# A change to a kernel

A Trainium2 kernel in raw Bass. Each change is traced through the code before it is run; then its result is given, and at the end why.

## The inputs

From the reference program:

~~~python
kernel_name = 'mk_gnn_resnorm_d2_gnn_r32_375d34'
~~~

The reference program's inputs, by name, type and shape:

~~~text
x: float32 [3125, 256]
src: int32 [53125]
dst: int32 [53125]
edge_weight: float32 [53125]
L0_gnn_W_self: float32 [3, 256, 256]
L0_gnn_W_neigh: float32 [3, 256, 256]
L0_gnn_bias: float32 [3, 256]
~~~

## The kernel

This version passes the check below. Parts that the changes do not touch are left out, as marked.

~~~python
from contextlib import ExitStack
import concourse.bass as bass
from concourse import mybir
ALU = mybir.AluOpType
ACT = mybir.ActivationFunctionType
AX = mybir.AxisListType
F32 = mybir.dt.float32
F16 = mybir.dt.float16
I32 = mybir.dt.int32
N = 3125
D = 256
E = 53125
LAYERS = 3
NP = 125
NT = N // NP
G5 = 5
NG = N // G5
GT = NG // NT
WIN = 128
ROWS = E // NP
KT = D // 128
LO = 2048.0
CHUNKS = (8, 8, 9)
BANKS = ((4, 4), (4, 4), (4, 4, 1))
NC_ROW = G5 * len(CHUNKS)
NB_TILE = sum(len(b) for b in BANKS)
NB_ROW = G5 * NB_TILE
GW = 52
EPS = 1e-5
MAGIC = 12582912.0
HI_MAX = 60000.0
SLOTS = 3
def before(v, period, slots):
    if v >= slots:
        return v - slots
    last = (period - 1) - ((period - 1 - v) % slots)
    return last - period
def after(engine, sem, count):
    if isinstance(count, int) and count <= 0:
        return
    engine.wait_ge(sem, count)
class Steps:
    def __init__(self, engine, sem):
        self.engine, self.sem, self.base, self.start, self.k = engine, sem, 0, 0, 0
    def row(self, j, per):
        self.start, self.k = self.base + per * j, 0
    def end_rows(self, per):
        assert self.k == per, (self.k, per)
        self.base += G5 * per
        self.start, self.k = self.base, 0
    def __call__(self, instruction):
        instruction.then_inc(self.sem, 1)
        self.k += 1
        self.engine.wait_ge(self.sem, self.start + self.k)
    def done(self):
        self.base += self.k
        self.start, self.k = self.base, 0
def build(nc, x, pairs, dst, heads, ew, w_self, w_neigh, bias, bias_cols, out, feat_t):
    with ExitStack() as ctx:
        def sb(name, shape, dt):
            return ctx.enter_context(nc.sbuf_tensor(name, shape, dt))
        def ps(name, shape):
            return ctx.enter_context(nc.psum_tensor(name, shape, F32))
        def sem(name):
            return ctx.enter_context(nc.semaphore(name))
        counts_mem = sb("counts", [NP, NT * G5 * NG + 1], F16)
        counts = counts_mem[:, 0:NT * G5 * NG].rearrange("p (a g) -> p a g", g=NG)
        messages = sb("messages", [NP, NT, 2 * D], F16)
        hot_mem = sb("hot", [128, 4 * NP * 9], F16)
        hot = hot_mem[:, :].rearrange("p (r s n) -> p r s n", r=2, s=2)
        early = sb("early", [128, NP * 9 + 2 * NG + 1], F16)
        feat_in = sb("feat_in", [128, SLOTS, D], F32)
        feat_out = sb("feat_out", [128, SLOTS, D], F32)
        wn = sb("wn", [128, KT, D], F32)
        ws = sb("ws", [128, KT, D], F32)
        ident = sb("ident", [128, 128], F32)
        bias_t = sb("bias_t", [128, LAYERS, KT], F32)
        win_w = sb("win_w", [NP, WIN], F32)
        win_s = sb("win_s", [NP, WIN], F32)
        win_j = sb("win_j", [NP, WIN], F32)
        rest = sb("rest", [NP, 2, D], F32)
        degree = sb("degree", [NP, NT], F32)
        inv_deg = sb("inv_deg", [NP, NT], F32)
        square = sb("square", [NP, D], F32)
        squares = sb("squares", [NP, D], F32)
        small = sb("small", [NP, 64], F32)
        ramp9 = early[:, 0:NP * 9].rearrange("p (v n) -> p v n", n=9)
        key_src = early[:, NP * 9:NP * 9 + NG]
        key_dst = early[:, NP * 9 + NG:NP * 9 + 2 * NG]
        late = early[:, :].bitcast(F32)
        w1 = late[:, 0:KT * D].rearrange("p (k n) -> p k n", k=KT)
        bias_row = late[0:NP, KT * D:KT * D + D]
        ramp_d = late[:, 768:768 + D]
        slot_no = late[0:GW, 1024:1024 + WIN]
        tmp, tmp_i = counts_mem[:, :].bitcast(F32), counts_mem[:, :].bitcast(I32)
        def area(base, k, n, view=tmp):
            return view[:, base:base + k * n].rearrange("p (k n) -> p k n", k=k)
        rows_a, rows_b = tmp_i[:, 0:ROWS], tmp_i[:, 512:512 + ROWS]
        heads_i, heads_f = tmp_i[:, 1024:1024 + ROWS], tmp[:, 1536:1536 + ROWS]
# ... lines 100 to 119 left out
        agg = [ps(f"agg{q}", [128, 512]) for q in range(3)]
        own = [ps(f"own{q}", [128, 512]) for q in range(2)]
        turn = [ps(f"turn{q}", [128, 512]) for q in range(2)]
        mix = ps("mix", [128, 512])
# ... lines 124 to 133 left out
        dve_step, keys_ok, keys_turned, act_step = sem("dve_step"), sem("keys_ok"), sem("keys_turned"), sem("act_step")
        keys_kept = sem("keys_kept")
        hot_ok, summed, kept = sem("hot_ok"), sem("summed"), sem("kept")
        xt_kept, feat_read = sem("xt_kept"), sem("feat_read")
        msg_ok, hi_ok, rest_ok, lo_ok = sem("msg_ok"), sem("hi_ok"), sem("rest_ok"), sem("lo_ok")
        range_seen = sem("range_seen")
        agg_ok, h_ok = sem("agg_ok"), sem("h_ok")
        h_turned, ht_kept = sem("h_turned"), sem("ht_kept")
        late_ok, edges_ok, edges_turned, factor_ok, scattered, w1_ok = (
            sem("late_ok"), sem("edges_ok"), sem("edges_turned"), sem("factor_ok"), sem("scattered"), sem("w1_ok"))
        xb_ok, var_ok, root_ok, mixed, out_ok = (
            sem("xb_ok"), sem("var_ok"), sem("root_ok"), sem("mixed"), sem("out_ok"))
        var2_ok, root2_ok, res_ok = sem("var2_ok"), sem("root2_ok"), sem("res_ok")
        x_tiles = x.rearrange("(t p j) f -> t p j f", t=G5, p=NP)
        out_tiles = out.rearrange("(t p j) f -> t p j f", t=G5, p=NP)
        self_w = w_self.rearrange("l (k p) n -> l p k n", p=128)
        neigh_w = w_neigh.rearrange("l (k p) n -> l p k n", p=128)
        def in_slot(q):
            return feat_in[:, q, 0:KT * NP].rearrange("p (k n) -> p k n", k=KT)
        def out_slot(q):
            return feat_out[:, q, 0:KT * NP].rearrange("p (k n) -> p k n", k=KT)
        per_row = [len([b for b in range(G5) if b % SLOTS == q]) for q in range(SLOTS)]
        def nth(n, j, b):
            if b < 0:
                j, b = j - 1, b + G5
            return per_row[b % SLOTS] * (G5 * n + j) + b // SLOTS + 1
        def rows(engine, body):
            body(0)
            with engine.Fori(1, G5) as j:
                body(j)
        block = ctx.enter_context(nc.Block())
        @block.sync
        def _(sp):
            sp.dma_start(heads_i, heads.rearrange("(a r) -> a r", a=1).broadcast_to([NP, ROWS])
                         ).then_inc(heads_in, 16)
            sp.dma_start(bias_t[:, :, :], bias_cols).then_inc(bias_in, 16)
            sp.dma_start(wn[:, :, :], neigh_w[0]).then_inc(wn_in, 16)
            sp.dma_start(ws[:, :, :], self_w[0]).then_inc(ws_in, 16)
            def load_x(j):
                for b in range(G5):
                    after(sp, feat_read, G5 * j + before(b, G5, SLOTS) + 1)
                    sp.dma_start(feat_in[0:NP, b % SLOTS, :], x_tiles[b, :, j, :]
                                 ).then_inc(feat_loaded[b % SLOTS], 16)
            for j in range(G5):
                load_x(j)
            def load_features(layer, n, fresh):
                def load(j):
                    if fresh:
                        for q in range(SLOTS):
                            sp.wait_ge(feat_stored[q], 16 * per_row[q] * (G5 * layer + j + 1))
                    for b in range(G5):
                        sp.wait_ge(feat_read, NT * n + G5 * j + before(b, G5, SLOTS) + 1)
                        sp.dma_start(feat_in[:, b % SLOTS, 0:KT * NP], feat_t[layer, G5 * j + b]
                                     ).then_inc(feat_loaded[b % SLOTS], 16)
                        if n == 5:
                            if j == 0 and b < SLOTS:
                                sp.wait_ge(feat_stored[b], 16 * per_row[b] * G5 * LAYERS)
                            after(sp, h_ok, 2 * NT + G5 * j + before(b, G5, SLOTS) + 1)
                            sp.dma_start(feat_out[0:NP, b % SLOTS, :], x_tiles[b, :, j, :]
                                         ).then_inc(x_loaded[b % SLOTS], 16)
                for j in range(G5):
                    load(j)
            for layer in range(LAYERS):
                if layer:
                    load_features(layer, 2 * layer, True)
                    sp.wait_ge(feat_read, 2 * NT * layer)
                    sp.dma_start(ws[:, :, :], self_w[layer]).then_inc(ws_in, 16)
                load_features(layer, 2 * layer + 1, layer == 0)
                if layer + 1 < LAYERS:
                    sp.wait_ge(feat_read if layer else msg_ok, NT * (2 * layer + 1))
                    sp.dma_start(wn[:, :, :], neigh_w[layer + 1]).then_inc(wn_in, 16)
        @block.gpsimd
        def _(pool):
            nc.gpsimd.memset(ident[:, :], 0.0).then_inc(pool_step, 1)
            nc.gpsimd.iota(thr_i, pattern=[[NG, 5]], base=0, channel_multiplier=G5).then_inc(constants, 1)
# ... lines 209 to 227 left out
            nc.gpsimd.indirect_dma_start(
                out=win_w[:, :], out_offset=None, in_=ew.rearrange("(n a) -> n a", a=1),
                in_offset=bass.IndirectOffsetOnAxis(ap=start_i[:, 0:1], axis=0),
                bounds_check=E, oob_is_err=False).then_inc(win_w_in, 16)
            def see_range(layer):
                def row(j):
                    for b in range(G5):
                        at = 2 * (NT * layer + G5 * j + b)
                        pool.wait_ge(hi_ok, NT * layer + G5 * j + b + 1)
                        pool.wait_ge(range_seen, at + 2)
                        tile = messages[:, G5 * j + b, 0:D]
                        nc.gpsimd.tensor_tensor(square[:, :], tile, tile, ALU.mult).then_inc(range_seen, 1)
                        pool.wait_ge(range_seen, at + 3)
                        nc.gpsimd.tensor_tensor(squares[:, :], squares[:, :], square[:, :], ALU.add
                                                ).then_inc(range_seen, 1)
                rows(pool, row)
            see_range(0)
            pool.wait_ge(hot_ok, NC_ROW * G5)
            nc.gpsimd.iota(slot_no, pattern=[[1, WIN]], base=1, channel_multiplier=0,
                           allow_small_or_imprecise_dtypes=True).then_inc(late_ok, 1)
            nc.gpsimd.iota(ramp_d, pattern=[[1, D]], base=0, channel_multiplier=0,
                           allow_small_or_imprecise_dtypes=True).then_inc(late_ok, 1)
            pool.dma_start(bias_row, bias[LAYERS - 1:LAYERS, :].broadcast_to([NP, D])).then_inc(bias_row_in, 16)
            see_range(1)
            see_range(2)
            pool.wait_ge(bias_row_in, 16)
            def store_out(j, b):
                j, b = (j - 1, b + G5) if b < 0 else (j, b)
                pool.wait_ge(res_ok, G5 * j + b + 1)
                pool.dma_start(out_tiles[b, :, j, :], res_sb[:, b % 2, :]).then_inc(out_stored[b % 2], 16)
            def add_bias(j):
                for b in range(G5):
                    q = b % SLOTS
                    pool.wait_ge(x_loaded[q], 16 * nth(0, j, b))
                    nc.gpsimd.tensor_tensor(feat_out[0:NP, q, :], feat_out[0:NP, q, :], bias_row,
                                            ALU.add).then_inc(xb_ok, 1)
                    if not (isinstance(j, int) and b == 0):
                        store_out(j, b - 1)
            rows(pool, add_bias)
            store_out(G5, -1)
            pool.wait_ge(out_stored[0], 16 * 15)
            pool.wait_ge(out_stored[1], 16 * 10)
        @block.tensor
        def _(pe):
            pe.wait_ge(constants, 3)
            pe.wait_ge(keys_ok, 1)
            for bank, keys in ((own, vc), (turn, vd)):
                for t in range(5):
                    to = bank[t // 4][:, WIN * (t % 4):WIN * (t % 4) + NP]
                    ins = nc.tensor.transpose(to, keys[:, t, :], ident[0:NP, 0:NP])
            ins.then_inc(keys_turned, 1)
            pe.wait_ge(keys_kept, 4)
            def build_row(j):
                for b in range(G5):
                    tile = G5 * j + b
                    def turn_x():
                        pe.wait_ge(feat_loaded[b % SLOTS], 16 * nth(0, j, b))
                        after(pe, xt_kept, G5 * j + before(b, G5, 2) + 1)
                        for k in range(KT):
                            ins = nc.tensor.transpose(turn[b % 2][:, k * NP:(k + 1) * NP],
                                                      feat_in[0:NP, b % SLOTS, k * 128:(k + 1) * 128],
                                                      ident[0:NP, 0:NP])
                        ins.then_inc(feat_read, 1)
                    def message():
                        if b == 0 and isinstance(j, int):
                            pe.wait_ge(wn_in, 16)
                        pe.wait_ge(xt_kept, tile + 1)
                        after(pe, rest_ok, G5 * j + before(b, G5, 2) + 1)
                        for k in range(KT):
                            ins = nc.tensor.matmul(own[b % 2][0:NP, 0:D], out_slot(b % SLOTS)[:, k, :],
                                                   wn[:, k, :], start=(k == 0), stop=(k == KT - 1))
                        ins.then_inc(msg_ok, 1)
                    turn_x()
                    u = b * NB_TILE
# ... lines 302 to 317 left out
            def aggregate(layer):
                n = 2 * layer + 1
                def turn_h(j, b):
                    t = NT * layer + G5 * j + b
                    pe.wait_ge(h_ok, t + 1)
                    after(pe, ht_kept, t)
                    for k in range(KT):
                        ins = nc.tensor.transpose(turn[0][:, k * NP:(k + 1) * NP],
                                                  h_sb[:, b % G5 % 2, k * 128:(k + 1) * 128], ident[0:NP, 0:NP])
                    ins.then_inc(h_turned, 1)
                def mix_h(j, b):
                    t = G5 * j + b
                    pe.wait_ge(ht_kept, 2 * NT + t + 1)
                    after(pe, out_ok, t)
                    for k in range(KT):
                        ins = nc.tensor.matmul(mix[0:NP, 0:D], ut_sb[:, b % G5 % 2, k, :], w1[:, k, :],
                                               start=(k == 0), stop=(k == KT - 1))
                    ins.then_inc(mixed, 1)
                def scatter(groups, first):
                    for q, g in enumerate(groups):
                        pe.wait_ge(factor_ok, first + q + 1)
                        for k, bank in enumerate((mix, turn[1])):
                            ins = nc.tensor.matmul(bank[:, bass.ds(g * 5, 5)], factor[:, q % 2, k * 128:(k + 1) * 128],
                                                   hot_j[:, g, :], start=True, stop=True)
                        ins.then_inc(scattered, 1)
                def row(j):
                    for b in range(G5):
                        tile = NT * layer + G5 * j + b
                        lagged = not (isinstance(j, int) and b == 0)
                        pe.wait_ge(feat_loaded[b % SLOTS], 16 * nth(n, j, b))
                        after(pe, h_ok, NT * layer + G5 * j + before(b, G5, 2) + 1)
                        for k in range(KT):
                            ins = nc.tensor.matmul(own[b % 2][0:NP, 0:D], in_slot(b % SLOTS)[:, k, :],
                                                   ws[:, k, :], start=(k == 0), stop=(k == KT - 1))
                        ins.then_inc(feat_read, 1)
                        after(pe, h_ok, NT * layer + G5 * j + before(b, G5, 3) + 1)
                        for s in range(NT):
                            ins = nc.tensor.matmul(agg[b % 3][0:NP, :], counts[:, G5 * s + j, b * NP:(b + 1) * NP],
                                                   messages[:, s, :], start=(s == 0), stop=(s == NT - 1))
                            if s == 12 and lagged:
                                turn_h(j, b - 1)
                            if s == 20 and layer == 2 and lagged:
                                mix_h(j, b - 1)
                            if s == 16 and layer == 1:
                                t = G5 * j + b
                                scatter((2 * t, 2 * t + 1), 2 * t)
                        ins.then_inc(agg_ok, 1)
                if layer == 0:
                    pe.wait_ge(kept, NB_ROW * G5)
                pe.wait_ge(ws_in, 16 * (layer + 1))
                pe.wait_ge(lo_ok, NT * (layer + 1))
                rows(pe, row)
                turn_h(G5, -1)
                if layer == 1:
                    scatter((GW - 2, GW - 1), GW - 2)
                if layer == 2:
                    mix_h(G5, -1)
            def messages_of(layer):
                n = 2 * layer
                pe.wait_ge(wn_in, 16 * (layer + 1))
                pe.wait_ge(h_ok, NT * layer)
                def row(j):
                    for b in range(G5):
                        pe.wait_ge(feat_loaded[b % SLOTS], 16 * nth(n, j, b))
                        after(pe, rest_ok, NT * layer + G5 * j + before(b, G5, 2) + 1)
                        for k in range(KT):
                            ins = nc.tensor.matmul(own[b % 2][0:NP, 0:D], in_slot(b % SLOTS)[:, k, :],
                                                   wn[:, k, :], start=(k == 0), stop=(k == KT - 1))
                        ins.then_inc(feat_read, 1)
                rows(pe, row)
            aggregate(0)
            pe.wait_ge(edges_ok, 1)
            for q, window in enumerate((win_w, win_s, win_j)):
                ins = nc.tensor.transpose(turn[1][:, q * GW:(q + 1) * GW], window[0:GW, :], ident[0:GW, 0:GW])
            ins.then_inc(edges_turned, 1)
            messages_of(1)
            aggregate(1)
            messages_of(2)
            pe.wait_ge(w1_ok, 2)
            aggregate(2)
        @block.scalar
        def _(act):
            act.dma_start(rows_a, dst[0:E].rearrange("(p n) -> p n", n=ROWS)).then_inc(rows_in, 16)
            act.dma_start(rows_b, dst[1:E + 1].rearrange("(p n) -> p n", n=ROWS)).then_inc(rows_in, 16)
            act.wait_ge(keys_turned, 1)
            for bank, keys in ((own, key_src), (turn, key_dst)):
                nc.scalar.activation(keys[:, 0:4 * NP].rearrange("p (t g) -> p t g", t=4),
                                     bank[0][:, :].rearrange("p (t g) -> p t g", g=WIN)[:, :, 0:NP],
                                     ACT.Copy).then_inc(keys_kept, 1)
                nc.scalar.activation(keys[:, 4 * NP:NG], bank[1][:, 0:NP], ACT.Copy).then_inc(keys_kept, 1)
            def build_row(j):
                for b in range(G5):
                    tile = G5 * j + b
                    q = b % SLOTS
                    act.wait_ge(feat_read, tile + 1)
                    after(act, feat_stored[q], 16 * (nth(0, j, b) - 1))
                    after(act, msg_ok, G5 * j + before(b, G5, SLOTS) + 1)
                    nc.scalar.activation(feat_out[:, q, 0:KT * NP], turn[b % 2][:, 0:KT * NP],
                                         ACT.Copy).then_inc(xt_kept, 1)
                    u = b * NB_TILE
                    g = b * GT
                    for c in range(len(CHUNKS)):
                        for m in BANKS[c]:
                            act.wait_ge(summed, NB_ROW * j + u + 1)
                            nc.scalar.activation(counts[:, :, bass.ds(j * NP + g, m)],
                                                 built[u % 4][0:NP, 0:m * NP].rearrange("p (m k) -> p k m", m=m),
                                                 ACT.Copy).then_inc(kept, 1)
                            u += 1
                            g += m
                        if c == 0:
                            act.wait_ge(xt_kept, tile + 1)
                            act.dma_start(feat_t[0, tile], feat_out[:, q, 0:KT * NP]).then_inc(feat_stored[q], 16)
                            act.wait_ge(msg_ok, tile + 1)
                            nc.scalar.activation(messages[:, tile, 0:D], own[b % 2][0:NP, 0:D],
                                                 ACT.Copy).then_inc(hi_ok, 1)
            act.wait_ge(win_w_in, 16)
            rows(act, build_row)
            act.wait_ge(bias_in, 16)
            def keep_h(layer):
                def row(j):
                    for b in range(G5):
                        q, t = b % SLOTS, NT * layer + G5 * j + b
                        act.wait_ge(h_turned, t + 1)
                        act.wait_ge(feat_stored[q], 16 * (nth(layer + 1, j, b) - 1))
                        for k in range(KT):
                            ins = nc.scalar.activation(out_slot(q)[:, k, :], turn[0][:, k * NP:(k + 1) * NP], ACT.Relu,
                                                       bias=bias_t[:, layer, k:k + 1])
                        ins.then_inc(ht_kept, 1)
                        act.wait_ge(ht_kept, t + 1)
                        act.dma_start(feat_t[layer + 1, G5 * j + b], feat_out[:, q, 0:KT * NP]
                                      ).then_inc(feat_stored[q], 16)
                rows(act, row)
            def keep_hi(layer):
                act.wait_ge(agg_ok, NT * layer)
                act.wait_ge(range_seen, 2 * NT * layer + 2)
                def row(j):
                    for b in range(G5):
                        act.wait_ge(feat_read, 2 * NT * layer + G5 * j + b + 1)
                        nc.scalar.activation(messages[:, G5 * j + b, 0:D], own[b % 2][0:NP, 0:D],
                                             ACT.Copy).then_inc(hi_ok, 1)
                rows(act, row)
            keep_h(0)
            act.wait_ge(edges_turned, 1)
            nc.scalar.activation(turned, turn[1][:, 0:3 * GW].rearrange("p (q g) -> p q g", q=3),
                                 ACT.Copy).then_inc(act_step, 1)
            keep_hi(1)
            keep_h(1)
            act.wait_ge(scattered, GW)
            for k, bank in enumerate((mix, turn[1])):
                nc.scalar.activation(w1[:, k, :], bank[:, 0:D], ACT.Copy).then_inc(w1_ok, 1)
            keep_hi(2)
            def finish_ut(j, b):
                j, b = (j - 1, b + G5) if b < 0 else (j, b)
                t = G5 * j + b
                act.wait_ge(h_turned, 2 * NT + t + 1)
                after(act, mixed, G5 * j + before(b, G5, 2) + 1)
                nc.scalar.activation(ut_sb[:, b % 2, :, :],
                                     turn[0][:, 0:KT * NP].rearrange("p (k n) -> p k n", k=KT),
                                     ACT.Copy).then_inc(ht_kept, 1)
                act.wait_ge(var2_ok, t + 1)
                nc.scalar.activation(small[:, 20:21], small[:, 19:20], ACT.Sqrt, bias=small[:, 40:41]
                                     ).then_inc(root2_ok, 1)
            def row(j):
                for b in range(G5):
                    if not (isinstance(j, int) and b == 0):
                        finish_ut(j, b - 1)
                    act.wait_ge(var_ok, G5 * j + b + 1)
                    nc.scalar.activation(small[:, 8:9], small[:, 7:8], ACT.Sqrt, bias=small[:, 40:41]
                                         ).then_inc(root_ok, 1)
            rows(act, row)
            finish_ut(G5, -1)
        @block.vector
        def _(dve):
            step = Steps(dve, dve_step)
            v = nc.vector
            dve.wait_ge(constants, 3)
            step(v.tensor_copy(thr, thr_i))
            step(v.memset(small[:, 40:41], EPS))
            dve.wait_ge(heads_in, 16)
            step(v.tensor_copy(heads_f, heads_i))
            for t in range(5):
                step(v.tensor_scalar(junk, heads_f, thr[:, t:t + 1], 0.0, ALU.is_lt, ALU.add,
                                     accum_out=cnt[:, t:t + 1]))
            step(v.tensor_scalar(head_row, cnt, 1.0, 0.0, ALU.subtract, ALU.max))
            v.tensor_copy(row_i, head_row).then_inc(rows_at, 1)
            dve.wait_ge(rows_in, 32)
            step(v.tensor_tensor(junk, rows_a, rows_b, ALU.is_gt))
            step(v.tensor_reduce(small[:, 41:42], junk, AX.X, ALU.max))
            dve.wait_ge(found_in, 80)
            step(v.tensor_copy(found_f, found_i))
            for t in range(5):
# ... lines 509 to 512 left out
            v.tensor_copy(start_i, head_row).then_inc(windows_at, 1)
            dve.wait_ge(win_in, 80)
            step(v.tensor_copy(f_src, win[:, :, :, 1]))
            step(v.tensor_copy(f_dst, win[:, :, :, 0]))
# ... lines 517 to 546 left out
            def split(layer, tile, b):
                dve.wait_ge(hi_ok, NT * layer + tile + 1)
                after(dve, lo_ok, NT * layer + tile - b + before(b, G5, 2) + 1)
                v.tensor_tensor(rest[:, b % 2, :], own[b % 2][0:NP, 0:D], messages[:, tile, 0:D],
                                ALU.subtract).then_inc(rest_ok, 1)
                dve.wait_ge(rest_ok, NT * layer + tile + 1)
                v.tensor_scalar(messages[:, tile, D:2 * D], rest[:, b % 2, :], LO, None, ALU.mult).then_inc(lo_ok, 1)
# ... lines 554 to 571 left out
            def make_h(layer, j, b):
                t = NT * layer + G5 * j + b
                dve.wait_ge(agg_ok, t + 1)
                step(v.tensor_scalar(agg_sb[:, b % 2, :], agg[b % 3][0:NP, D:2 * D], 1.0 / LO, None, ALU.mult))
                step(v.tensor_tensor(agg_sb[:, b % 2, :], agg_sb[:, b % 2, :], agg[b % 3][0:NP, 0:D], ALU.add))
                after(dve, h_turned, NT * layer + G5 * j + before(b, G5, 2) + 1)
                return v.scalar_tensor_tensor(out=h_sb[:, b % 2, :], in0=agg_sb[:, b % 2, :],
                                              scalar=inv_deg[:, bass.ds(G5 * j + b, 1)], in1=own[b % 2][0:NP, 0:D],
                                              op0=ALU.mult, op1=ALU.add)
            def split_rows(layer):
                dve.wait_ge(agg_ok, NT * layer)
                def row(j):
                    for b in range(G5):
                        split(layer, G5 * j + b, b)
                rows(dve, row)
# ... lines 587 to 593 left out
            def last_use(i, n):
                mine = win_k[:, bass.ds(i, n)].unsqueeze(2).broadcast_to([GW, n, WIN])
                theirs = win_k.unsqueeze(1).broadcast_to([GW, n, WIN])
                step(v.tensor_tensor(same[:, 0:n, :], mine, theirs, ALU.is_equal))
                step(v.tensor_tensor(same[:, 0:n, :], same[:, 0:n, :],
                                     slot_no.unsqueeze(1).broadcast_to([GW, n, WIN]), ALU.mult))
                step(v.tensor_reduce(last[:, bass.ds(i, n)], same[:, 0:n, :], AX.X, ALU.max))
            def row0(j):
                step.row(j, 5 * G5)
                for b in range(G5):
                    make_h(0, j, b).then_inc(h_ok, 1)
                    last_use((G5 * j + b) * 5, 5)
# ... lines 606 to 610 left out
            step(v.scalar_tensor_tensor(out=last, in0=win_k, scalar=5.0 * D + 0.5, in1=last,
                                        op0=ALU.is_lt, op1=ALU.mult))
            dve.wait_ge(win_w_in, 16)
            v.tensor_tensor(win_w[0:GW, :], win_w[0:GW, :], last, ALU.mult).then_inc(edges_ok, 1)
            split_rows(1)
            dve.wait_ge(act_step, 1)
            for j in range(5):
                ins = v.tensor_scalar(hot_j[:, :, j], turned[:, 2, :], float(j), None, ALU.is_equal)
            step(ins)
            step.done()
            def make_factor(g, q):
                after(dve, scattered, g - 1)
                v.tensor_scalar(factor[:, q, :], ramp_d, turned[:, 1, bass.ds(g, 1)], turned[:, 0, bass.ds(g, 1)],
                                ALU.is_equal, ALU.mult).then_inc(factor_ok, 1)
            def row1(j):
                step.row(j, 2 * G5)
                for b in range(G5):
                    for q in range(2):
                        make_factor(2 * (G5 * j + b) + q, q)
                    make_h(1, j, b).then_inc(h_ok, 1)
            rows(dve, row1)
            step.end_rows(2 * G5)
            for q in range(2):
                make_factor(GW - 2 + q, q)
            split_rows(2)
            def norm(value, at, t, var, root):
                step(v.bn_stats(small[:, at:at + 6], value))
                v.memset(small[:, 60:61], 0.0)
                v.bn_aggr(small[:, at + 6:at + 8], small[:, at:at + 6]).then_inc(var, 1)
                dve.wait_ge(root, t + 1)
                step(v.reciprocal(small[:, at + 9:at + 10], small[:, at + 8:at + 9]))
            def nth2(j, b):
                return (3, 2)[b % 2] * j + b // 2 + 1
            def finish(j, b):
                j, b = (j - 1, b + G5) if b < 0 else (j, b)
                t = G5 * j + b
                r = res_sb[:, b % 2, :]
                dve.wait_ge(mixed, t + 1)
                after(dve, out_stored[b % 2], 16 * (nth2(j, b) - 1))
                v.tensor_tensor(r, h_sb[:, b % 2, :], mix[0:NP, 0:D], ALU.add).then_inc(out_ok, 1)
                dve.wait_ge(out_ok, t + 1)
                norm(r, 12, t, var2_ok, root2_ok)
                v.tensor_scalar(r, r, small[:, 18:19], small[:, 21:22], ALU.subtract, ALU.mult).then_inc(res_ok, 1)
            def row2(j):
                step.row(j, 8 * G5)
                if not isinstance(j, int):
                    step.start = step.start - 2
                for b in range(G5):
# ... lines 659 to 661 left out
                    step(make_h(2, j, b))
                    z = h_sb[:, b % 2, :]
                    dve.wait_ge(xb_ok, t + 1)
                    step(v.tensor_tensor(z, z, feat_out[0:NP, b % SLOTS, :], ALU.add))
                    norm(z, 0, t, var_ok, root_ok)
                    v.tensor_scalar(z, z, small[:, 6:7], small[:, 9:10], ALU.subtract, ALU.mult).then_inc(h_ok, 1)
            row2(0)
            with dve.Fori(1, G5) as j:
                row2(j)
            step.base, step.k = step.base + 5 * 8 * G5 - 2, 0
            step.start = step.base
            finish(G5, -1)
_OUT = (N, D)
def kernel(x, src, dst, edge_weight, L0_gnn_W_self, L0_gnn_W_neigh, L0_gnn_bias):
    import numpy as np
    import concourse.bacc as bacc
    from concourse.bass_utils import run_bass_kernel_spmd as run
    src, dst, ew = np.asarray(src), np.asarray(dst), np.asarray(edge_weight)
    dst_pad = np.concatenate([dst, np.full(WIN, N, dst.dtype)])
    src_pad = np.concatenate([src, np.zeros(WIN, src.dtype)])
    arrays = {
        "x": np.asarray(x),
        "pairs": np.ascontiguousarray(np.stack([dst_pad, src_pad], 1)),
        "dst": dst_pad,
        "heads": np.ascontiguousarray(dst[::NP]),
        "ew": np.concatenate([ew, np.zeros(WIN, ew.dtype)]),
        "w_self": np.asarray(L0_gnn_W_self),
        "w_neigh": np.asarray(L0_gnn_W_neigh),
        "bias": np.asarray(L0_gnn_bias),
        "bias_cols": np.ascontiguousarray(np.asarray(L0_gnn_bias).reshape(LAYERS, KT, 128).transpose(2, 0, 1)),
    }
    nc = bacc.Bacc("TRN2", target_bir_lowering=False, num_devices=1)
    args = [nc.dram_tensor(k, v.shape, mybir.dt.from_np(v.dtype), kind="ExternalInput").ap()
            for k, v in arrays.items()]
    out = nc.dram_tensor("out", _OUT, F32, kind="ExternalOutput").ap()
    feat_t = nc.dram_tensor("feat_t", (LAYERS, NT, 128, KT * NP), F32, kind="Internal").ap()
    build(nc, *args, out, feat_t)
    return run(nc, [arrays], core_ids=[0]).results[0]["out"]
~~~

## The check

Each version is built for the chip and then run in the instruction-level simulator with its race detector on. The run must end, and the outputs must be finite and agree with the reference within bounds. A version can fail by a data race, a semaphore race, a deadlock, NaN or inf, wrong values, a read of memory that it has not written, or a refusal by the build. The simulator fills memory that was never written with NaN and refuses most reads of bytes that still belong to an earlier tile.

## Change 1, to the kernel above

~~~diff
--- before.py
+++ after.py
@@ -55,7 +55,7 @@
     def done(self):
         self.base += self.k
         self.start, self.k = self.base, 0
-def build(nc, x, pairs, dst, heads, ew, w_self, w_neigh, bias, bias_cols, out, feat_t):
+def build(nc, x, pairs, dst, heads, ew, w_self, w_neigh, bias, bias_cols, out, feat_t, g_feat, g_matrix):
     with ExitStack() as ctx:
         def sb(name, shape, dt):
             return ctx.enter_context(nc.sbuf_tensor(name, shape, dt))
@@ -78,12 +78,14 @@
         win_w = sb("win_w", [NP, WIN], F32)
         win_s = sb("win_s", [NP, WIN], F32)
         win_j = sb("win_j", [NP, WIN], F32)
-        rest = sb("rest", [NP, 2, D], F32)
+        rest_t = sb("rest", [128, 2 * D], F32)
+        rest = rest_t[0:NP, :].rearrange("p (r f) -> p r f", r=2)
         degree = sb("degree", [NP, NT], F32)
         inv_deg = sb("inv_deg", [NP, NT], F32)
         square = sb("square", [NP, D], F32)
         squares = sb("squares", [NP, D], F32)
         small = sb("small", [NP, 64], F32)
+        general = sb("general", [1, 1], I32)
         ramp9 = early[:, 0:NP * 9].rearrange("p (v n) -> p v n", n=9)
         key_src = early[:, NP * 9:NP * 9 + NG]
         key_dst = early[:, NP * 9 + NG:NP * 9 + 2 * NG]
@@ -143,6 +145,8 @@
             sem("late_ok"), sem("edges_ok"), sem("edges_turned"), sem("factor_ok"), sem("scattered"), sem("w1_ok"))
         xb_ok, var_ok, root_ok, mixed, out_ok = (
             sem("xb_ok"), sem("var_ok"), sem("root_ok"), sem("mixed"), sem("out_ok"))
+        checks_ok, checked, general_ok, special_done = (
+            sem("checks_ok"), sem("checked"), sem("general_ok"), sem("special_done"))
         var2_ok, root2_ok, res_ok = sem("var2_ok"), sem("root2_ok"), sem("res_ok")
         x_tiles = x.rearrange("(t p j) f -> t p j f", t=G5, p=NP)
         out_tiles = out.rearrange("(t p j) f -> t p j f", t=G5, p=NP)
@@ -161,6 +165,31 @@
             body(0)
             with engine.Fori(1, G5) as j:
                 body(j)
+        def gen(base, n, view=tmp):
+            return view[:, base:base + n]
+        g_ramp, g_hot = gen(0, N), gen(3200, N)
+        g_sum = area(6400, NT, D + 1)
+        g_rows = gen(12900, D + 1)
+        g_later, g_keys, g_same = gen(13200, NP), gen(13400, NP), gen(13600, NP)
+        g_h, g_mean, g_x, g_st = gen(13800, D), gen(14100, D), gen(14400, D), gen(14700, D)
+        g_bias = gen(15000, LAYERS * D)
+        g_zero = gen(15800, 512)
+        g_t = rest_t[:, 0:4 * NP].rearrange("p (q n) -> p q n", q=4)
+        g_c = gen(16400, 32)
+        g_pair, g_idx, g_part = gen(16500, 2, tmp_i), gen(16504, 1, tmp_i), gen(16506, 1, tmp_i)
+        g_w = gen(16508, 1)
+        g_hot_rows, g_step2 = sem("general_rows"), sem("general_place")
+        g_names = ("const", "step", "in", "pair", "got", "hot", "sum", "add", "key", "keys_t", "idx", "scat", "zeroed",
+                   "tile", "mean", "tr", "kept", "prod", "var", "root", "unit", "st", "stored", "w", "cleared")
+        (g_const, g_step, g_in, g_pair_in, g_got, g_hot_ok, g_summed, g_added, g_key_ok, g_keys_t, g_idx_ok, g_scat,
+         g_zeroed, g_tile_in, g_mean_ok, g_turned, g_kept, g_prod, g_var, g_root, g_unit, g_st_ok, g_stored, g_w_in,
+         g_cleared) = (sem("general_" + n) for n in g_names)
+        def if_general(engine, body):
+            engine.wait_ge(general_ok, 1)
+            flag = engine.value_load(general[0:1, 0:1], min_val=0, max_val=1)
+            with engine.If(flag > 0):
+                engine.wait_ge(special_done, 1)
+                body()
         block = ctx.enter_context(nc.Block())
         @block.sync
         def _(sp):
@@ -267,6 +296,30 @@
             store_out(G5, -1)
             pool.wait_ge(out_stored[0], 16 * 15)
             pool.wait_ge(out_stored[1], 16 * 10)
+            nc.gpsimd.memset(square[:, :], 0.0).then_inc(special_done, 1)
+            def general_path():
+                nc.gpsimd.iota(g_ramp, pattern=[[1, N]], base=0, channel_multiplier=0,
+                               allow_small_or_imprecise_dtypes=True).then_inc(g_const, 1)
+                nc.gpsimd.iota(g_part, pattern=[[0, 1]], base=0, channel_multiplier=1).then_inc(g_const, 1)
+                nc.gpsimd.memset(g_zero, 0.0).then_inc(g_zeroed, 1)
+                pool.wait_ge(g_zeroed, 1)
+                nc.gpsimd.memset(g_rows[:, D:D + 1], 1.0).then_inc(g_const, 1)
+                with pool.Fori(0, ROWS) as r:
+                    pool.wait_ge(g_w_in, r * 16 + 16)
+                    pool.wait_ge(g_idx_ok, r + 1)
+                    nc.gpsimd.tensor_tensor(g_c[:, 31:32], g_zero[:, 0:1], g_zero[:, 0:1], ALU.add)
+                    nc.gpsimd.indirect_dma_start(
+                        out=g_matrix, out_offset=bass.IndirectOffsetOnAxis(ap=g_idx[:, 0:1], axis=0),
+                        in_=g_w, in_offset=None, bounds_check=D * D - 1, oob_is_err=False).then_inc(g_scat, 16)
+                for layer in range(LAYERS):
+                    with pool.Fori(0, ROWS) as r:
+                        pool.wait_ge(g_got, r + (layer * ROWS + 1))
+                        nc.gpsimd.tensor_tensor(g_c[:, 31:32], g_zero[:, 0:1], g_zero[:, 0:1], ALU.add)
+                        nc.gpsimd.indirect_dma_start(
+                            out=g_rows[:, 0:D], out_offset=None, in_=x if layer == 0 else g_feat[layer - 1],
+                            in_offset=bass.IndirectOffsetOnAxis(ap=g_idx[:, 0:1], axis=0),
+                            bounds_check=N - 1, oob_is_err=False).then_inc(g_hot_rows, 16)
+            if_general(pool, general_path)
         @block.tensor
         def _(pe):
             pe.wait_ge(constants, 3)
@@ -394,7 +447,53 @@
             aggregate(1)
             messages_of(2)
             pe.wait_ge(w1_ok, 2)
+            pe.wait_ge(checks_ok, 1)
+            nc.tensor.matmul(turn[1][0:1, 0:2], small[:, 45:46], small[:, 43:45], start=True, stop=True
+                             ).then_inc(checked, 1)
             aggregate(2)
+            def general_path():
+                pe.wait_ge(g_const, 3)
+                with pe.Fori(0, ROWS) as r:
+                    pe.wait_ge(g_key_ok, r + 1)
+                    nc.tensor.transpose(turn[0][0:NP, 0:NP], g_keys, ident[0:NP, 0:NP]).then_inc(g_keys_t, 1)
+                pe.wait_ge(g_in, 32)
+                banks = agg + own + turn + [mix]
+                for layer in range(LAYERS):
+                    with pe.Fori(0, ROWS) as r:
+                        pe.wait_ge(g_hot_rows, r * 16 + 16 * (layer * ROWS + 1))
+                        pe.wait_ge(g_hot_ok, r + (layer * ROWS + 1))
+                        for t in range(NT):
+                            if t >= len(banks):
+                                pe.wait_ge(g_added, r * NT + (layer * ROWS * NT + t - len(banks) + 1))
+                            nc.tensor.matmul(banks[t % len(banks)][0:NP, 0:D + 1], g_hot[:, t * NP:(t + 1) * NP],
+                                             g_rows, start=True, stop=True).then_inc(g_summed, 1)
+                    pe.wait_ge(g_in, 32 + 32 * (layer + 1))
+                    with pe.Fori(0, NT) as t:
+                        at = t + (NT * layer + 1)
+                        pe.wait_ge(g_tile_in, at * 32)
+                        pe.wait_ge(g_mean_ok, at)
+                        for q, side in enumerate((g_h, g_mean)):
+                            for k in range(KT):
+                                ins = nc.tensor.transpose(agg[0][:, (2 * q + k) * NP:(2 * q + k + 1) * NP],
+                                                          side[:, k * 128:(k + 1) * 128], ident[0:NP, 0:NP])
+                        ins.then_inc(g_turned, 1)
+                        pe.wait_ge(g_kept, at if layer < 2 else t * 2 + (2 * NT + 1))
+                        for q in range(4):
+                            ins = nc.tensor.matmul(own[0][0:NP, 0:D], g_t[:, q, :], (ws, wn)[q // 2][:, q % 2, :],
+                                                   start=(q == 0), stop=(q == 3))
+                        ins.then_inc(g_prod, 1)
+                        if layer == 2:
+                            pe.wait_ge(g_unit, t + 1)
+                            for k in range(KT):
+                                ins = nc.tensor.transpose(agg[0][:, k * NP:(k + 1) * NP],
+                                                          g_mean[:, k * 128:(k + 1) * 128], ident[0:NP, 0:NP])
+                            ins.then_inc(g_turned, 1)
+                            pe.wait_ge(g_kept, t * 2 + (2 * NT + 2))
+                            for k in range(KT):
+                                ins = nc.tensor.matmul(own[1][0:NP, 0:D], g_t[:, k, :], w1[:, k, :],
+                                                       start=(k == 0), stop=(k == 1))
+                            ins.then_inc(g_prod, 1)
+            if_general(pe, general_path)
         @block.scalar
         def _(act):
             act.dma_start(rows_a, dst[0:E].rearrange("(p n) -> p n", n=ROWS)).then_inc(rows_in, 16)
@@ -486,6 +585,45 @@
                                          ).then_inc(root_ok, 1)
             rows(act, row)
             finish_ut(G5, -1)
+            def general_path():
+                act.dma_start(g_bias, bias.rearrange("(a l) d -> a (l d)", a=1).broadcast_to([NP, LAYERS * D])
+                              ).then_inc(g_in, 16)
+                act.wait_ge(g_zeroed, 1)
+                for half in range(2):
+                    act.dma_start(g_matrix.rearrange("(p n) a -> p (n a)", n=1024)[:, half * 512:half * 512 + 512],
+                                  g_zero[0:64, :]).then_inc(g_cleared, 16)
+                act.wait_ge(g_cleared, 32)
+                with act.Fori(0, ROWS) as r:
+                    act.dma_start(g_pair, pairs[bass.ds(r * NP, NP), :]).then_inc(g_pair_in, 16)
+                    act.dma_start(g_w, ew[bass.ds(r * NP, NP)].rearrange("(p a) -> p a", a=1)).then_inc(g_w_in, 16)
+                    act.wait_ge(g_scat, r * 16 + 16)
+                act.dma_start(w1, g_matrix.rearrange("(k p n) a -> p k (n a)", k=KT, p=128)).then_inc(g_in, 16)
+                for layer in range(LAYERS):
+                    with act.Fori(0, ROWS) as r:
+                        act.dma_start(g_pair, pairs[bass.ds(r * NP, NP), :]).then_inc(g_pair_in, 16)
+                        act.wait_ge(g_added, (r + (layer * ROWS + 1)) * NT)
+                    act.dma_start(wn[:, :, :], neigh_w[layer]).then_inc(g_in, 16)
+                    act.dma_start(ws[:, :, :], self_w[layer]).then_inc(g_in, 16)
+                    feat = x if layer == 0 else g_feat[layer - 1]
+                    to = out if layer == LAYERS - 1 else g_feat[layer]
+                    with act.Fori(0, NT) as t:
+                        act.dma_start(g_h, feat[bass.ds(t * NP, NP), :]).then_inc(g_tile_in, 16)
+                        act.dma_start(g_x, x[bass.ds(t * NP, NP), :]).then_inc(g_tile_in, 16)
+                        for q in range(2 if layer == 2 else 1):
+                            act.wait_ge(g_turned, t + (NT * layer + 1) if layer < 2 else t * 2 + (2 * NT + 1 + q))
+                            n = 4 if q == 0 else 2
+                            nc.scalar.activation(g_t[:, 0:n, :],
+                                                 agg[0][:, 0:n * NP].rearrange("p (q n) -> p q n", q=n),
+                                                 ACT.Copy).then_inc(g_kept, 1)
+                            if layer == 2:
+                                act.wait_ge(g_var, t * 2 + (1 + q))
+                                nc.scalar.activation(g_c[:, 8:9], g_c[:, 7:8], ACT.Sqrt, bias=small[:, 40:41]
+                                                     ).then_inc(g_root, 1)
+                        act.wait_ge(g_st_ok, t + (NT * layer + 1))
+                        act.dma_start(to[bass.ds(t * NP, NP), :], g_st).then_inc(g_stored, 16)
+                        act.wait_ge(g_stored, t * 16 + 16 * (NT * layer + 1))
+                act.wait_ge(g_stored, 16 * NT * LAYERS)
+            if_general(act, general_path)
         @block.vector
         def _(dve):
             step = Steps(dve, dve_step)
@@ -633,6 +771,18 @@
             for q in range(2):
                 make_factor(GW - 2 + q, q)
             split_rows(2)
+            dve.wait_ge(range_seen, 2 * NT * LAYERS + 2)
+            step(v.tensor_reduce(small[:, 42:43], squares[:, :], AX.X, ALU.add))
+            step(v.tensor_scalar(small[:, 42:43], small[:, 42:43], HI_MAX * HI_MAX, None, ALU.is_lt))
+            step(v.scalar_tensor_tensor(out=small[:, 43:44], in0=small[:, 41:42], scalar=1.0,
+                                        in1=small[:, 42:43], op0=ALU.add, op1=ALU.subtract))
+            step(v.tensor_reduce(small[:, 44:45], degree[:, :], AX.X, ALU.add))
+            v.memset(small[:, 45:46], 1.0).then_inc(checks_ok, 1)
+            dve.wait_ge(checked, 1)
+            step(v.tensor_scalar(small[0:1, 46:47], turn[1][0:1, 1:2], float(E), None, ALU.not_equal))
+            step(v.tensor_scalar(small[0:1, 47:48], turn[1][0:1, 0:1], 0.0, None, ALU.is_gt))
+            step(v.tensor_tensor(small[0:1, 46:47], small[0:1, 46:47], small[0:1, 47:48], ALU.max))
+            v.tensor_copy(general[0:1, 0:1], small[0:1, 46:47]).then_inc(general_ok, 1)
             def norm(value, at, t, var, root):
                 step(v.bn_stats(small[:, at:at + 6], value))
                 v.memset(small[:, 60:61], 0.0)
@@ -671,6 +821,86 @@
             step.base, step.k = step.base + 5 * 8 * G5 - 2, 0
             step.start = step.base
             finish(G5, -1)
+            def general_path():
+                dve.wait_ge(g_const, 3)
+                one = Steps(dve, g_step)
+                one(v.tensor_copy(g_c[:, 0:1], g_part))
+                one(v.tensor_scalar(g_later, g_ramp[:, 0:NP], g_c[:, 0:1], None, ALU.is_gt))
+                one.done()
+                per = 7
+                with dve.Fori(0, ROWS) as r:
+                    one.row(r, per)
+                    dve.wait_ge(g_pair_in, r * 16 + 16)
+                    one(v.tensor_copy(g_c[:, 1:3], g_pair))
+                    one(v.tensor_scalar(g_c[:, 3:5], g_c[:, 1:3], float(D), None, ALU.is_lt))
+                    one(v.tensor_tensor(g_c[:, 3:4], g_c[:, 3:4], g_c[:, 4:5], ALU.mult))
+                    one(v.scalar_tensor_tensor(out=g_c[:, 5:6], in0=g_c[:, 2:3], scalar=float(D), in1=g_c[:, 1:2],
+                                               op0=ALU.mult, op1=ALU.add))
+                    one(v.scalar_tensor_tensor(out=g_c[:, 5:6], in0=g_c[:, 5:6], scalar=-float(D * D),
+                                               in1=g_c[:, 3:4], op0=ALU.add, op1=ALU.mult))
+                    v.tensor_scalar(g_keys, g_zero[:, 0:NP], g_c[:, 5:6], None, ALU.add).then_inc(g_key_ok, 1)
+                    dve.wait_ge(g_keys_t, r + 1)
+                    one(v.scalar_tensor_tensor(out=g_same, in0=turn[0][0:NP, 0:NP], scalar=g_c[:, 5:6], in1=g_later,
+                                               op0=ALU.is_equal, op1=ALU.mult))
+                    one(v.tensor_reduce(g_c[:, 6:7], g_same, AX.X, ALU.max))
+                    v.scalar_tensor_tensor(out=g_c[:, 10:11], in0=g_c[:, 6:7], scalar=float(D * D), in1=g_c[:, 5:6],
+                                           op0=ALU.mult, op1=ALU.add).then_inc(g_step2, 1)
+                    dve.wait_ge(g_step2, r + 1)
+                    v.tensor_scalar(g_idx, g_c[:, 10:11], float(D * D), None, ALU.add).then_inc(g_idx_ok, 1)
+                assert one.k == per
+                one.base += ROWS * per
+                one.start, one.k = one.base, 0
+                dve.wait_ge(g_in, 32)
+                def general_norm(value, t, q):
+                    one(v.bn_stats(g_c[:, 12:18], value))
+                    v.memset(g_c[:, 30:31], 0.0)
+                    v.bn_aggr(g_c[:, 6:8], g_c[:, 12:18]).then_inc(g_var, 1)
+                    dve.wait_ge(g_root, t * 2 + (1 + q))
+                    one(v.reciprocal(g_c[:, 9:10], g_c[:, 8:9]))
+                for layer in range(LAYERS):
+                    one(v.memset(g_sum, 0.0))
+                    one.done()
+                    with dve.Fori(0, ROWS) as r:
+                        one.row(r, 1)
+                        dve.wait_ge(g_pair_in, r * 16 + 16 * ((layer + 1) * ROWS + 1))
+                        v.tensor_copy(g_idx, g_pair[:, 1:2]).then_inc(g_got, 1)
+                        one(v.tensor_copy(g_c[:, 1:2], g_pair[:, 0:1]))
+                        v.tensor_scalar(g_hot, g_ramp, g_c[:, 1:2], None, ALU.is_equal).then_inc(g_hot_ok, 1)
+                        banks = agg + own + turn + [mix]
+                        for t in range(NT):
+                            dve.wait_ge(g_summed, r * NT + (layer * ROWS * NT + t + 1))
+                            v.tensor_tensor(g_sum[:, t, :], g_sum[:, t, :], banks[t % len(banks)][0:NP, 0:D + 1],
+                                            ALU.add).then_inc(g_added, 1)
+                    one.base += ROWS
+                    one.start, one.k = one.base, 0
+                    dve.wait_ge(g_added, (layer + 1) * ROWS * NT)
+                    per = 3 if layer < 2 else 9
+                    with dve.Fori(0, NT) as t:
+                        one.row(t, per)
+                        at = t + (NT * layer + 1)
+                        degrees = g_sum[:, t, D:D + 1]
+                        one(v.tensor_scalar(g_c[:, 2:3], degrees, 1.0, None, ALU.max))
+                        one(v.reciprocal(g_c[:, 3:4], g_c[:, 2:3]))
+                        v.tensor_scalar(g_mean, g_sum[:, t, 0:D], g_c[:, 3:4], None, ALU.mult).then_inc(g_mean_ok, 1)
+                        dve.wait_ge(g_prod, at if layer < 2 else t * 2 + (2 * NT + 1))
+                        one(v.tensor_tensor(g_st, own[0][0:NP, 0:D], g_bias[:, layer * D:(layer + 1) * D], ALU.add))
+                        if layer < 2:
+                            v.tensor_scalar(g_st, g_st, 0.0, None, ALU.max).then_inc(g_st_ok, 1)
+                        else:
+                            dve.wait_ge(g_tile_in, at * 32)
+                            one(v.tensor_tensor(g_st, g_st, g_x, ALU.add))
+                            general_norm(g_st, t, 0)
+                            v.tensor_scalar(g_mean, g_st, g_c[:, 6:7], g_c[:, 9:10], ALU.subtract, ALU.mult
+                                            ).then_inc(g_unit, 1)
+                            dve.wait_ge(g_prod, t * 2 + (2 * NT + 2))
+                            one(v.tensor_tensor(g_st, g_mean, own[1][0:NP, 0:D], ALU.add))
+                            general_norm(g_st, t, 1)
+                            v.tensor_scalar(g_st, g_st, g_c[:, 6:7], g_c[:, 9:10], ALU.subtract, ALU.mult
+                                            ).then_inc(g_st_ok, 1)
+                    assert one.k == per, (one.k, per)
+                    one.base += NT * per
+                    one.start, one.k = one.base, 0
+            if_general(dve, general_path)
 _OUT = (N, D)
 def kernel(x, src, dst, edge_weight, L0_gnn_W_self, L0_gnn_W_neigh, L0_gnn_bias):
     import numpy as np
@@ -695,5 +925,7 @@
             for k, v in arrays.items()]
     out = nc.dram_tensor("out", _OUT, F32, kind="ExternalOutput").ap()
     feat_t = nc.dram_tensor("feat_t", (LAYERS, NT, 128, KT * NP), F32, kind="Internal").ap()
-    build(nc, *args, out, feat_t)
+    g_feat = [nc.dram_tensor(f"g_feat{q}", (N, D), F32, kind="Internal").ap() for q in range(LAYERS - 1)]
+    g_matrix = nc.dram_tensor("g_matrix", (D * D, 1), F32, kind="Internal").ap()
+    build(nc, *args, out, feat_t, g_feat, g_matrix)
     return run(nc, [arrays], core_ids=[0]).results[0]["out"]
~~~

### Trace

1. The diff, hunk by hunk.
   - `build` takes `g_feat` and `g_matrix`.
   - `rest` becomes a view of `rest_t` [128, 512] F32; `general` [1, 1] I32 is added.
   - Four semaphores are added: `checks_ok`, `checked`, `general_ok`, `special_done`.
   - `gen` views over `counts_mem`, about 27 `general_*` semaphores and `if_general` are added.
   - Pool: a memset of `square` increments `special_done`, then a conditional body.
   - PE: a wait on `checks_ok`, a 1x2 matmul into `turn[1]`, then, after `aggregate(2)`, a conditional body.
   - Scalar: a conditional body at the end.
   - Vector, after `split_rows(2)`: eight check instructions around one matmul, seven of them through `step`, ending with `general_ok`. After the last `finish`, a conditional body using a new counter `one`.
   - Host: two `g_feat` tensors and `g_matrix` in DRAM.

2. Space. Printed SBUF tensors per partition, in bytes: counts 156252, messages 25600, hot 9000, early 4752, feat_in and feat_out 6144, wn and ws 4096, ident 512, bias_t 24, windows 1536, rest 2048, degrees 200, square and squares 2048, small 256, general 4. The sum is 212472. With every tensor rounded up to 32 bytes it is 212608. The Trainium skill gives about 208 KiB usable, which is 212992. `rest_t` costs no extra, since [125, 2, 256] already used 2048 bytes per partition. This fits, as far as the printed lines show.

3. `gen` ranges. `counts_mem` has 25*5*625+1 = 78126 F16 elements, or 39063 F32. The highest new index is 16508, so every view is inside. `g_sum` spans 6400 to 12825, and `g_rows` starts at 12900. `g_t` needs 500 of 512 columns. These bytes are touched only inside the conditional bodies, after `special_done`.

4. The `turn[1]` bank. Could the check matmul land while ScalarE still reads it? ScalarE's last read is the copy into `w1`, and PE holds at `pe.wait_ge(w1_ok, 2)` just before. In `aggregate(2)`, `scatter` runs only for layer 1, and `turn_h` uses `turn[0]`. VectorE reads `turn[1][0:1, ...]` after `dve.wait_ge(checked, 1)`. The bank is ordered.

5. Operands of that matmul. `small[:, 45:46]` is written by the memset carrying `checks_ok`. Columns 43 and 44 are each followed by a `step` wait before that memset issues. Contraction is over 125 partitions with M=1 and N=2, in F32 throughout. `squares` is read after `range_seen` reaches 2*25*3+2 = 152, Pool's last accumulation. Column 41 comes from the early `tensor_reduce`. Columns 41 to 47 do not meet the norm columns 0 to 9, 12 to 21, 40 or 60.

6. Deadlock between the check and layer 2? VectorE waits for Pool's `see_range(2)`, which needs `hi_ok` from `keep_hi(2)`, which needs `feat_read` from `messages_of(2)`. PE has issued `messages_of(2)` before it waits on `checks_ok`. `split_rows(2)` releases `rest_ok` before the check begins. No cycle appears.

7. Pool's memset of `square`. The last add reads `square` and increments `range_seen` to 152. VectorE waits for 152 before any `res_ok`, and Pool waits for `res_ok` in `store_out`. The overwrite is ordered through that chain.

8. The flag. For valid inputs, column 43 is 0+1-1 = 0 per partition and the degree total should equal E. The four `if_general` readers wait on `general_ok`, which is incremented once. With the flag at 0 the bodies are skipped; `special_done` then has no waiter that must run.

9. The step counter. `Steps.__call__` waits for `self.start + self.k`, while `row` sets `self.start, self.k = self.base + per * j, 0`. Only `done` and `end_rows` advance `base`. After `step.end_rows(2 * G5)`, call the base B; `start` is B, `k` is 0, and the semaphore `dve_step` is B. `make_factor` and `split` do not use `step`.
   The check then makes seven calls: reduce, compare, scalar_tensor_tensor, reduce, and after `checked` three more. They wait for B+1 to B+7, and the semaphore ends at B+7. The final `tensor_copy` goes on `general_ok`. Does anything fold those seven into `base`? The next printed lines are `def norm`, `nth2`, `finish` and `row2`; there is no `step.done()`.

10. First trip of `row2(0)`. `step.row(j, 8 * G5)` sets `start = B + 0` and `k = 0`. Lines 659 to 661 inside the loop are left out; they follow `step.row`. The count of eight per tile is already met by the printed calls: `make_h` two, its own `step` one, the add one, `norm` two, and `norm` in `finish` two. The printed end, `5 * 8 * G5 - 2`, also agrees with 198 steps before the last `finish`.
   In `make_h(2, 0, 0)`, the first `step` writes `agg_sb[:, 0, :]` and waits for B+1. The semaphore already reads B+7, so the wait is met before that instruction completes. The next instruction, `v.tensor_tensor(agg_sb..., agg_sb..., agg..., ALU.add)`, reads and rewrites those bytes. Its own wait, B+2, is met as well, and `scalar_tensor_tensor` reads `agg_sb` next. The waits between them, on `h_turned`, concern PE and order nothing here.

11. Does engine order close it? The Trainium skill states that VectorE's DRAIN does not make a same-engine read after write safe, and that without a semaphore the tail of a tile can be read stale. No other increment stands between the two.

12. Later trips. For j=1, `start` is B+40-2 = B+38, while the real count at that point is B+7+38 = B+45. At j=4 it is B+158 against B+165. The lag of seven persists, so each wait asks for an instruction seven steps old. The add into `z`, `bn_stats`, and the reciprocal before the scaling by `small[:, 9:10]` are affected too, as is `finish(G5, -1)`.

13. The counter `one`. After two set-up steps `one.done()` is called, and each loop advances `one.base` by hand: 425*7, 425, 25*3 or 25*9. The memset of `g_sum` is followed by `one.done()`. This counter is consistent, and it lies in a skipped body.

14. Weighing. Space, the `turn[1]` bank, the wait chain and the flag close. The seven uncounted check steps leave every layer-2 VectorE step wait satisfied early, on every schedule, from the first `make_h(2, 0, 0)`. The values might still come out right in a simulator that runs the engine in order, but the unordered write and read of `agg_sb` should be met by the race detector. The forecast is a data race.

Verdict before the run: it fails with a data race (chance of passing: 4 in 100).

### Result

The version failed with a data race.

~~~text
RaceCondition: Single-core race (core 0)
READ(hot) without proper synchronization with prior op WRITE(hot) which is DVE instruction #674, but this READ is only synchronized with DVE instructions through #672.
Prior Instruction I-8875 : DVE TensorScalarPtr wait:S[agg_ok]>=51 out=[dt.float32@hot_set:[[2250, 125], [1, 256]]] in=[dt.float32@agg0_set+256:[[512, 125], [1, 256]], 0.00048828125] op0=AluOpType.mult reverse0=False op1=AluOpType.bypass reverse1=False apply_transpose=False is_tensor_scalar_addr=False is_scalar_tensor_tensor=False is_tensor_tensor_scan=False negate_second_output=False  update:S[dve_step]++1
Current Instruction I-8877 : DVE TensorTensor wait:S[dve_step]>=255 out=[dt.float32@hot_set:[[2250, 125], [1, 256]]] in=[dt.float32@hot_set:[[2250, 125], [1, 256]], dt.float32@agg0_set:[[512, 125], [1, 256]]] op=AluOpType.add  update:S[dve_step]++1
~~~

## Trying a fix

Steps 9 and 10 found this fault. The current add's wait, `dve_step` >= 255, is B+2, so B is 253, while seven check steps already brought the semaphore to 260. The prior write waits for `agg_ok` >= 51, tile 0 of layer 2. `base` must absorb those seven.

~~~diff
--- before.py
+++ after.py
@@ -784,4 +784,5 @@
             step(v.tensor_tensor(small[0:1, 46:47], small[0:1, 46:47], small[0:1, 47:48], ALU.max))
             v.tensor_copy(general[0:1, 0:1], small[0:1, 46:47]).then_inc(general_ok, 1)
+            step.done()
             def norm(value, at, t, var, root):
                 step(v.bn_stats(small[:, at:at + 6], value))
~~~

`step.done()` adds k = 7 to `base`, so `row2` starts at 260 and its first waits are 261 and 262. Later rows and the last `finish` derive from the same base. No increment, wait or byte of memory is added. A second fault could still show in the flag: if left-out lines clamp `degree`, the total may differ from E; the conditional bodies are also untried. The counts themselves close, so passing is likely. Chance of passing: 88 in 100.

The patched version passed the check.

The pass confirms that one `step.done()` cures the fault; the patched version was not run on a chip. It folds in the existing increments, gives up no part of the change and adds no more order than `Steps` intends. The cause's "is B+2, so B is 253" is false, and so is the forecast's 260: the add carries the wait issued before it, B+1, so B is 254, the new base 261, and the first waits 262 and 263. The `degree` clamp was a guess at left-out lines.

## Why change 1 failed

The rule comes from the code: `Steps.__call__` waits for a value that `row` resets from `self.base`, so every call since the last fold that `per * j` does not count has to be in the base before `row` runs. In the original kernel no step call stood between `end_rows` and `row2`, so the base matched.

On a chip, the Trainium skill's VectorE page reports a [P,1] statistic read stale as the next op's scalar. The reciprocal into `small[:, 9:10]`, used at once as a scalar, has that form. Stale data for the reported full-tile pair was not run.

The trace in hindsight. The forecast of a data race was right. Steps 9 and 10 decided it.

False, without effect on the finding:
- Step 1, "eight check instructions around one matmul": there are nine, seven through `step` plus the `checks_ok` memset and the `general_ok` copy.
- Step 3, "These bytes are touched only inside the conditional bodies": the same memory is `counts`, read by the matmuls in `aggregate`, and `rest`, used by `split`; only the new view names are confined there.
- Step 9, "Only `done` and `end_rows` advance `base`": the hand-written `step.base, step.k = step.base + 5 * 8 * G5 - 2, 0` advances it too, after `row2`.

Step 2's space total and step 10's count lean on left-out lines. The runs show that the version built, and the reported pair fits step 10. Step 14's remark about values in an in-order simulator is a guess, not run. The patched version passed with the flag's checks in place, which bears out steps 4 to 7 as far as this check reaches. The value of the flag is not printed, so the pass alone does not show that the conditional bodies were skipped, as steps 8 and 13 expect.

To carry over. When instructions that `per * j` does not count are added through a counter that derives its wait values from a stored base, check that the base is advanced before the next code that resets from it; otherwise every later wait is already met or too low.
